# A change to a kernel

A Trainium2 kernel in raw Bass. Each change is traced through the code before it is run; then its result is given, and at the end why.

## The inputs

From the reference program:

~~~python
kernel_name = 'mk_gnn_preln_d2_gnn_r8_b52c8a'
~~~

The reference program's inputs, by name, type and shape:

~~~text
x: float32 [6250, 128]
src: int32 [106250]
dst: int32 [106250]
edge_attr_128: float32 [106250, 128]
edge_weight: float32 [106250]
L0_gnn_W_msg: float32 [384, 128]
L0_gnn_W_self: float32 [128, 128]
L1_gnn_W1_l: float32 [128, 128]
L1_gnn_b1_l: float32 [128]
L1_gnn_W1_r: float32 [128, 128]
L1_gnn_W2_l: float32 [128, 128]
L1_gnn_b2_l: float32 [128]
L1_gnn_W2_r: float32 [128, 128]
~~~

## The kernel

This version passes the check below. Parts that the changes do not touch are left out, as marked.

~~~python
from contextlib import ExitStack
import concourse.bass as bass
from concourse import mybir
P = 128
NODES, EDGES, FEATS = 6250, 106250, 128
BLOCKS = -(-NODES // P)
USED = BLOCKS * P
TILES = 13
CHUNK = P * TILES
CHUNKS = -(-EDGES // CHUNK)
LINE = CHUNKS * TILES
ACC = (BLOCKS + 1) * P
PAD_NODE = ACC - 1
EPS = 1e-5
UNROLL = 7
STEPS = BLOCKS // UNROLL
PARTS = ((0, 4), (4, 3))
KEYS = BLOCKS
GROUP = 5
GCOLS = GROUP * KEYS
GROUPS = 20
NCHUNK = GROUPS * GROUP
BANKS = GROUPS // 2
BCOLS = 2 * GCOLS
HALF = GROUPS // 2
HNODES = HALF * GROUP
COUNTED = 63
HALVES = 2 * COUNTED
SUPER = 7
SNODES = SUPER * HNODES
SUPERS = 18
SEGMENTS = ((0, 2), (2, 4), (4, 6), (6, 7))
MIX_AT = {3: 0, 6: 1, 8: 2, 11: 3, 13: 4, 16: 5}
TURN_AT = {4: 0, 7: 1, 9: 2, 12: 3, 14: 4}
POINTS = CHUNKS * GROUPS // P
RECORD = 4
TILE = P * RECORD
USES = [range(t * P // GROUPS, min(COUNTED, ((t + 1) * P - 1) // GROUPS + 1)) for t in range(POINTS)]
TILE_AT = {0: 0, **{(-(-(t * P - GROUPS + 1) // GROUPS) - 2) // 2 * 2: t for t in range(1, POINTS)}}
assert all(c > USES[t - 2][-1] for c, t in TILE_AT.items() if t >= 2) and all(c < USES[t][0] or t == 0 for c, t in TILE_AT.items())
EDGE_WORDS = TILES * FEATS + 2 * TILES
BATCHES = (((0, 4), (4, 7), (7, 10)), ((0, 3), (3, 7), (7, 10)))
NODES_AT = (2, 0)
LATE = STEPS - 2
SCALE_1 = 2048.0
assert STEPS * UNROLL == BLOCKS and CHUNKS % 2 == 0 and CHUNKS * NCHUNK >= NODES
assert BCOLS <= 512 and SUPERS * SUPER <= HALVES and SUPERS * SNODES >= USED and SCALE_1 * P ** 0.5 < 65504
assert SUPERS % 2 == 0 and COUNTED == CHUNKS - 1 and COUNTED * NCHUNK >= USED
LINES = COUNTED * NCHUNK // (2 * GROUP * GROUP)
W_I, W_J, W_E, W_SELF, W1_L, W1_R, W2_L, W2_R = range(8)
def gnn_program(nc, x, src, dst, dst_lines, factor_lines, edges, weights, biases, out):
    f32, i32, f16 = mybir.dt.float32, mybir.dt.int32, mybir.dt.float16
    ALU = mybir.AluOpType
    ACT = mybir.ActivationFunctionType
    AX = mybir.AxisListType
    PADDED = CHUNKS * CHUNK
    x_v = x.rearrange("(t p) f -> p t f", p=P)
    src_v = src[0:PADDED].rearrange("(c p j) -> c p j", p=P, j=TILES)
    dst_v = dst[0:PADDED].rearrange("(c p j) -> c p j", p=P, j=TILES)
    edge_v = edges.rearrange("(c p) w -> c p w", p=P)
    def scratch(name, shape, dt=f32):
        return nc.dram_tensor(name, shape, dt, kind="Internal").ap()
    table = [scratch(f"h_table{n}", (USED, FEATS)) for n in range(3)]
    table_v = [t.rearrange("(t p) f -> p t f", p=P) for t in table]
    record = scratch("record", (PADDED + P, RECORD))
    node_rows = scratch("node_rows", (2, COUNTED * NCHUNK))
    inv_row = scratch("inv_row", (COUNTED * NCHUNK,))
    counts = scratch("counts", (HALVES, P, KEYS * HNODES), f16)
    ctx = ExitStack()
    ctx.enter_context(nc.allow_non_contiguous_dma(reason="a few thousand integers, once"))
    with ctx:
        def sb(name, shape, dt=f32):
            return ctx.enter_context(nc.sbuf_tensor(name, shape, dt))
        def ps(name, width=512):
            return ctx.enter_context(nc.psum_tensor(name, [P, width], f32))
        def sem(name):
            return ctx.enter_context(nc.semaphore(name))
        x_sb = sb("x_sb", [P, BLOCKS, FEATS])
        h_all = sb("h_all", [P, BLOCKS * FEATS])
        h_sb = h_all[:, :].rearrange("p (t f) -> p t f", f=FEATS)
        halves = h_all[:, :].bitcast(f16).rearrange("p (t h f) -> p t h f", t=BLOCKS, h=2)
        hT = sb("hT", [P, USED])
        ACCS, ROWS = 3 * ACC, TILES * FEATS
        GATHERED = ACCS + 3 * ROWS + 2 * EDGE_WORDS
        STAGED = KEYS * HNODES // 2
        RING = SUPER * KEYS * HNODES // 2
        POINTERS = CHUNKS * GROUPS
        REGION = max(GATHERED + 2 * STAGED, GATHERED + 2 * POINTERS + 1)
        region = sb("region", [P, REGION])
        sums_all = region[:, 0:ACCS].rearrange("p (n c) -> p n c", n=3)
        accA, accE, accN = (region[:, n * ACC:(n + 1) * ACC] for n in range(3))
        z_sb = accA[:, 0:USED].rearrange("p (t f) -> p t f", f=FEATS)
        rows = [region[:, ACCS + b * ROWS:ACCS + (b + 1) * ROWS].rearrange("p (j f) -> p j f", j=TILES) for b in range(2)]
        factor_line = region[:, ACCS + ROWS:ACCS + ROWS + LINE]
        edges_at = ACCS + 2 * ROWS
        edge_sb = [region[:, edges_at + b * EDGE_WORDS:edges_at + (b + 1) * EDGE_WORDS] for b in range(2)]
        attr = [e[:, 0:ROWS].rearrange("p (j f) -> p j f", j=TILES) for e in edge_sb]
        dst_i = [e[:, ROWS:ROWS + TILES].bitcast(i32) for e in edge_sb]
        factor = [e[:, ROWS + TILES:EDGE_WORDS] for e in edge_sb]
        hots_home = region[:, GATHERED - ROWS:GATHERED]
        onehot = hots_home.rearrange("p (j f) -> p j f", j=TILES)
        staged = [region[:, GATHERED + h * STAGED:GATHERED + (h + 1) * STAGED].bitcast(f16)
                  .rearrange("p (a d) -> p a d", a=KEYS) for h in range(2)]
        def carve(home, taken, width, dt=f32, partitions=P):
            taken[0] += width
            assert taken[0] <= home.shape[1]
            part = home[0:partitions, taken[0] - width:taken[0]]
            return part if dt is f32 else part.bitcast(dt)
        late_low, late_high = [0], [0]
        low_home, high_home = region[:, ACC:ACCS], region[:, ACCS:REGION]
        ring = [carve(high_home, late_high, RING, f16), carve(low_home, late_low, RING, f16)]
        inv_deg = [carve(low_home, late_low, SNODES) for _ in range(2)]
        deg_lines = carve(high_home, late_high, COUNTED * NCHUNK // LINES, f32, LINES)
        rest_sb = carve(high_home, late_high, UNROLL * FEATS).rearrange("p (t f) -> p t f", f=FEATS)
        in_hT, in_accN, in_hots, in_staged = [0], [0], [0], [0]
        src_line, prev_line, work_a, work_b = (carve(hT, in_hT, LINE, i32) for _ in range(4))
        dst_line = carve(hT, in_hT, LINE + 1, i32)
        part_i = [carve(hT, in_hT, LINE, i32) for _ in range(2)]
        line_now = dst_line[:, 1:LINE + 1]
        record_sb = carve(accN, in_accN, RECORD * LINE).rearrange("p (q r) -> p q r", r=RECORD)
        junk = [carve(accN, in_accN, LINE) for _ in range(2)]
        iota_i = carve(accN, in_accN, GCOLS + 1, i32)
        iota_step_i = carve(accN, in_accN, P, i32)
        point_first_i = carve(accN, in_accN, POINTS, i32)
        part_i32 = carve(accN, in_accN, 1, i32)
        point_first, line_lo, in_line, line_no, node_f, node_neg = (carve(accN, in_accN, POINTS) for _ in range(6))
        base_f, top_f = carve(accN, in_accN, CHUNKS, f32, 1), carve(accN, in_accN, CHUNKS, f32, 1)
        span_i = carve(accN, in_accN, CHUNKS, i32, 1)
        below_f = carve(accN, in_accN, POINTS)
        dst_parts = [carve(hots_home, in_hots, LINE // 2 + 1).bitcast(f16) for _ in range(2)]
        row_pick = carve(hots_home, in_hots, POINTS * P // 2).bitcast(f16).rearrange("p (t v) -> p t v", v=P)
        iota_step = carve(hots_home, in_hots, P // 2).bitcast(f16)
        staged_home = region[:, GATHERED:REGION]
        group_size = carve(staged_home, in_staged, POINTERS, f32, 1)
        below_row = carve(staged_home, in_staged, POINTERS + 1, f32, 1)
        GW = GCOLS + 1 + P
        GHOTS, OWN = 2 * GROUPS, 2
        in_h = [0]
        ghot_all = carve(h_all, in_h, GROUPS * GW // 2, f16)
        tile_raw = carve(h_all, in_h, TILE)
        tile_words = tile_raw.rearrange("p (e r) -> p e r", r=RECORD)
        tiles = [carve(h_all, in_h, TILE).rearrange("p (r k) -> p r k", r=RECORD) for t in range(2)]
        own_hot = carve(h_all, in_h, NCHUNK // 2, f16)
        own_weight = carve(h_all, in_h, NCHUNK)
        node_sb = [carve(h_all, in_h, 2 * NCHUNK, f32, 1) for b in range(2)]
        sums_sb = carve(h_all, in_h, 2 * P)
        def ghot(k):
            at = k * GW
            return ghot_all[:, at:at + GCOLS], ghot_all[:, at + GCOLS + 1:at + GW]
        src_i = [sb(f"src_i{b}", [P, TILES], i32) for b in range(2)]
        dst_rel = [sb(f"dst_rel{b}", [P, TILES]) for b in range(2)]
        first_edge = sb("first_edge", [P, POINTS], i32)
        first_key = sb("first_key", [P, POINTS])
        w_sb = sb("w_sb", [P, 8, FEATS])
        bias_sb = sb("bias_sb", [P, 2, FEATS])
        iota_h = sb("iota_h", [P, GCOLS + 1], f16)
        ident = sb("ident", [P, P])
        ones = sb("ones", [P, P])
        ones_h = sb("ones_h", [P, 2], f16)
        eps_col = sb("eps_col", [P, 1])
        part_col = sb("part_col", [P, 1])
        pad_rec = sb("pad_rec", [P, RECORD])
        line_first = sb("line_first", [P, 1])
        tests = sb("tests", [1, 3])
        fast_row = sb("fast_row", [1, 1], i32)
        unsorted = sb("unsorted", [P, 1])
        line_min, line_max = sb("line_min", [P, 1]), sb("line_max", [P, 1])
        win_row = sb("win_row", [1, CHUNKS + 1, 2], i32)
        base_bc = sb("base_bc", [P, CHUNKS])
        stats = sb("stats", [P, 2 * UNROLL, 6])
        meanvar = sb("meanvar", [P, BLOCKS, 2])
        top_parts = sb("top_parts", [P, len(SEGMENTS)])
        std = sb("std", [P, BLOCKS])
        rstd = sb("rstd", [P, BLOCKS])
        shift = sb("shift", [P, BLOCKS])
        top_col = sb("top_col", [P, 1])
        top_one = sb("top_one", [1, 1])
        top_bits = sb("top_bits", [P, 1], i32)
        scale_bits = sb("scale_bits", [P, 1], i32)
        unscale = sb("unscale", [P, 1])
        mark = sb("mark", [1, 2])
        table_mark = sb("table_mark", [1, len(SEGMENTS)])
        pool_turn = sb("pool_turn", [P, 1])
        psAE, psNS = ps("psAE", 1024), ps("psNS", 1024)
        psA, psE, psN = psAE[:, 0:512], psAE[:, 512:1024], psNS[:, 0:512]
        psS = psNS[:, 512:1024]
        psW = [ps(f"psW{n}", 1024) for n in range(2)]
        psB = [psW[n // 2][:, n % 2 * 512:n % 2 * 512 + 512] for n in range(4)]
        psC = (psB, [psE, psN, psS])
        turn_bank = [psN[:, :], psS[:, :]]
        ps_nodes = psB[3][0:1, 0:2 * NCHUNK]
        ps_tile = psB[3]
        SUMS_AT = 2 * P
        ps_rest = psB[2:4]
        scaled = scale_bits[:, :].bitcast(f32)
        psL = [psW[0], psW[1], psAE, psNS]
        def below_bank(t):
            return psNS[0:1, t * P:(t + 1) * P] if t < 8 else psAE[0:1, (t - 8) * P:(t - 7) * P]
        const_in = sem("const_in")
        x_in = [sem(f"x_in{s}") for s in range(STEPS)]
        line_in = sem("line_in")
        factor_in = sem("factor_in")
        consts = sem("consts")
        v_self = sem("v_self")
        parts_i = sem("parts_i")
        parts_f = sem("parts_f")
        pads_made = sem("pads_made")
        record_made = sem("record_made")
        lines_f, picks_base = sem("lines_f"), sem("picks_base")
        unsorted_ready = sem("unsorted_ready")
        slow_self = sem("slow_self")
        record_out = sem("record_out")
        span_v, span_t = sem("span_v"), sem("span_t")
        windows = sem("windows")
        picks = sem("picks")
        lined = sem("lined")
        line_read = [sem("line_read_v"), sem("line_read_a")]
        below_v, below_t, below_ready = sem("below_v"), sem("below_t"), sem("below_ready")
        test_t = sem("test_t")
        own_made, own_read = sem("own_made"), sem("own_read")
        fast_ready = sem("fast_ready")
        RUNS = ("main", "general")
        acc_zero = [sem(f"acc_zero_{r}") for r in RUNS]
        src_in = [[sem(f"src_in_{r}{b}") for b in range(2)] for r in RUNS]
        meta_in = [[sem(f"meta_in_{r}{b}") for b in range(2)] for r in RUNS]
        rows_in = [[sem(f"rows_in_{r}{b}") for b in range(2)] for r in RUNS]
        hot_ready = [sem(f"hot_ready_{r}") for r in RUNS]
        win_done = [sem(f"win_done_{r}") for r in RUNS]
        rows_used = [sem(f"rows_used_{r}") for r in RUNS]
        rel_ready = [sem(f"rel_ready_{r}") for r in RUNS]
        added = [sem(f"added_{r}") for r in RUNS]
        turns = [sem(f"turns_{r}") for r in RUNS]
        stats_ready = [sem(f"stats_ready{p}") for p in range(2)]
        var_ready = [sem(f"var_ready{p}") for p in range(2)]
# ... lines 235 to 248 left out
        node_in = sem("node_in")
        deg_in, inv_made, inv_out = sem("deg_in"), sem("inv_made"), sem("inv_out")
        staged_n = sem("staged_n")
        counts_out = [sem(f"counts_out{h}") for h in range(2)]
        PASSES = (1, 2)
# ... lines 254 to 272 left out
        def row(t3, t):
            return t3[:, bass.ds(t, 1), :].rearrange("p a f -> p (a f)")
        def tile_parts(c):
            out, k = [], 0
            while k < GROUPS:
                t, at = divmod(c * GROUPS + k, P)
                n = min(GROUPS - k, P - at)
                out.append((t, at, k, n))
                k += n
            return out
        def pairs(engine, step):
            step(0, True, False)
            with engine.Fori(1, CHUNKS // 2 - 1) as i:
                step(i, False, False)
            step(CHUNKS // 2 - 1, False, True)
        @block.sync
        def _(sp):
# ... lines 290 to 296 left out
            def load_sources(g, b, c):
                sp.dma_start(src_i[b][:, :], src_v[bass.ds(c, 1), :, :].rearrange("a p j -> p (a j)")).then_inc(src_in[g][b], 16)
            def load_edges(g, b, c):
                sp.dma_start(edge_sb[b][:, :], edge_v[bass.ds(c, 1), :, :].rearrange("a p n -> p (a n)")).then_inc(meta_in[g][b], 16)
            def load_targets(g, b, c):
                sp.dma_start(dst_i[b], dst_v[bass.ds(c, 1), :, :].rearrange("a p j -> p (a j)")).then_inc(meta_in[g][b], 16)
# ... lines 303 to 315 left out
            for c in range(CHUNKS):
                b = c % 2
                if c + 2 < CHUNKS:
# ... lines 319 to 321 left out
                    load_edges(0, b, c + 2)
                if c < COUNTED:
                    for h in range(2):
                        sp.wait_ge(staged_n, c * BANKS + (h + 1) * (BANKS // 2))
                        sp.dma_start(counts[c * 2 + h, :, :], staged[h].rearrange("p a d -> p (a d)")).then_inc(counts_out[h], 16)
                    sp.wait_ge(node_kept, c + 1)
                    sp.dma_start(node_rows[:, c * NCHUNK:(c + 1) * NCHUNK].rearrange("(a r) n -> a r n", a=1),
                                 node_sb[b].rearrange("a (r n) -> a r n", r=2)).then_inc(node_out[b], 16)
            for b in range(2):
# ... lines 331 to 333 left out
            with sp.If(fast):
                sp.dma_start(accN[:, 0:COUNTED * NCHUNK], node_rows[0:1, :].to_broadcast([P, COUNTED * NCHUNK])).then_inc(node_in, 16)
                for h in range(2):
                    sp.wait_ge(counts_out[h], 16 * COUNTED)
                sp.dma_start(deg_lines, node_rows[1, :].rearrange("(p n) -> p n", p=LINES)).then_inc(deg_in, 16)
                def load_counts(p, k):
                    sp.dma_start(ring[k % 2].rearrange("p (c n) -> p c n", c=SUPER),
                                 counts[k * SUPER:(k + 1) * SUPER, :, :].rearrange("c p n -> p c n")).then_inc(ring_in[p][k % 2], 16)
                def load_inverse(p, k):
                    sp.dma_start(inv_deg[k % 2], inv_row[k * SNODES:(k + 1) * SNODES].rearrange("(a n) -> a n", a=1)
                                 .to_broadcast([P, SNODES])).then_inc(inv_in[p][k % 2], 16)
                sp.wait_ge(added[0], CHUNKS + 1)
                load_counts(1, 0)
                sp.wait_ge(inv_made, 2)
                sp.dma_start(inv_row.rearrange("(p n) -> p n", p=LINES), deg_lines).then_inc(inv_out, 16)
                sp.wait_ge(inv_out, 16)
                for p in PASSES:
# ... lines 351 to 355 left out
                    else:
                        sp.wait_ge(super_done[1], SUPERS - 1)
                        load_counts(2, 0)
                        sp.wait_ge(super_read[1], SUPERS + 1)
                        load_inverse(2, 0)
                        sp.wait_ge(super_done[1], SUPERS)
                        load_counts(2, 1)
                        sp.wait_ge(super_read[1], SUPERS + 2)
                        load_inverse(2, 1)
                    for k in range(2, SUPERS):
                        sp.wait_ge(super_done[p], k - 1)
                        load_counts(p, k)
                        sp.wait_ge(super_read[p], k + 1)
                        load_inverse(p, k)
            with sp.Else():
                for h in range(2):
                    sp.wait_ge(counts_out[h], 16 * COUNTED)
                for p in range(3):
                    if p == 0:
# ... lines 375 to 378 left out
                    def load_meta(b, c):
                        (load_edges if p == 0 else load_targets)(1, b, c)
# ... lines 381 to 423 left out
            def rows_of(g, b, from_table):
                for j in range(TILES):
                    pool.indirect_dma_start(
                        out=rows[b][:, j, :], out_offset=None, in_=from_table[:, :],
                        in_offset=bass.IndirectOffsetOnAxis(ap=src_i[b][:, j:j + 1], axis=0),
                    ).then_inc(rows_in[g][b], 16)
            def gather_tile(t):
                if t == 0:
                    pool.wait_ge(firsts_ready, 1)
                    pool.wait_ge(record_out, 32)
                    pool.wait_ge(h_turned[0], BLOCKS)
                else:
                    pool.wait_ge(tile_turned, t)
                pool.indirect_dma_start(
                    out=tile_raw, out_offset=None, in_=record[:, :],
                    in_offset=bass.IndirectOffsetOnAxis(ap=first_edge[:, t:t + 1], axis=0),
                ).then_inc(tile_in, 16)
# ... lines 441 to 461 left out
                def step(i, first):
                    for b in range(2):
                        pool.wait_ge(turns[1], i * 2 + (p * (CHUNKS + 1) + b + 1))
                        pool.wait_ge(src_in[1][b], i * 16 + (p * CHUNKS // 2 + 1) * 16)
                        if not first:
                            pool.wait_ge(rows_used[1], i * 2 + (p * CHUNKS + b - 1))
                        pool.tensor_tensor(pool_turn[:, :], eps_col[:, :], eps_col[:, :], ALU.add).then_inc(turns[1], 1)
                        rows_of(1, b, from_table)
# ... lines 470 to 493 left out
        def _(act):
            act.wait_ge(consts, 12)
            def deviations(p, i):
                act.wait_ge(var_ready[p], i * UNROLL + UNROLL)
                at = bass.ds(i * UNROLL, UNROLL)
                nc.scalar.activation(std[:, at], meanvar[:, at, 1], ACT.Sqrt, bias=eps_col[:, 0:1]).then_inc(std_ready[p], 1)
            def normal_rows(p, i, to):
                act.wait_ge(norm_ready[p], i + 1)
                for k in range(UNROLL):
                    t = i * UNROLL + k
                    nc.scalar.activation(row(to, t), row(x_sb, t), ACT.Relu, bias=shift[:, bass.ds(t, 1)],
                                         scale=rstd[:, bass.ds(t, 1)]).then_inc(h_ready[p], 1)
            def high_half(p, i):
                at = bass.ds(i * UNROLL, UNROLL)
                act.wait_ge(h_ready[p], i * UNROLL + UNROLL)
                nc.scalar.activation(halves[:, at, 0, :], z_sb[:, at, :], ACT.Copy,
                                     scale=SCALE_1 if p == 1 else scaled[:, 0:1]).then_inc(halves_hi[p], 1)
# ... lines 511 to 531 left out
            def keep_sums(c):
                act.wait_ge(win_done[0], c + 1)
                if c:
                    act.wait_ge(sums_turned, c)
                nc.scalar.activation(sums_sb, psA[:, 0:2 * P], ACT.Copy).then_inc(sums_kept, 1)
            def keep_tile(t):
                act.wait_ge(tile_turned, t + 1)
                if t >= 2:
                    act.wait_ge(ghot_ready, (USES[t - 2][-1] + 1) * GHOTS)
                    act.wait_ge(own_ready, (USES[t - 2][-1] + 1) * OWN)
                nc.scalar.activation(tiles[t % 2].rearrange("p r k -> p (r k)"), ps_tile, ACT.Copy).then_inc(tile_kept, 1)
            def keep_counts(c, m, lo, hi):
                act.wait_ge(counted, c * 3 + (m + 1))
                for k in range(lo, hi):
                    h, at = k // (BANKS // 2), k % (BANKS // 2) * 2 * GROUP
                    if k % (BANKS // 2) == 0 and c:
                        act.wait_ge(counts_out[h], c * 16)
                    nc.scalar.activation(staged[h][:, :, at:at + 2 * GROUP], psC[(c + m) % 2][k - lo][:, 0:BCOLS].rearrange("p (d a) -> p a d", a=KEYS),
                                         ACT.Copy).then_inc(staged_n, 1)
            def keep_nodes(c, m):
                act.wait_ge(counted, c * 3 + (m + 1))
                if c >= 2:
                    act.wait_ge(node_out[c % 2], c // 2 * 16)
                nc.scalar.activation(node_sb[c % 2], ps_nodes, ACT.Copy).then_inc(node_kept, 1)
            for c in range(CHUNKS):
                keep_sums(c)
                if c == COUNTED:
                    break
                if c == 0:
# ... lines 561 to 597 left out
        def _(pe):
# ... lines 599 to 602 left out
            def turn(p, lo, hi):
                for s in range(lo, hi):
                    for q, (at, width) in enumerate(PARTS):
                        first = s * UNROLL + at
                        pe.wait_ge(h_ready[p], first + width)
                        if s:
                            pe.wait_ge(hT_ready[p], first + width - UNROLL)
                        for n in range(width):
                            last = nc.tensor.transpose(turn_bank[q][:, n * P:(n + 1) * P], (h_sb if p == 0 else z_sb)[:, first + n, :], ident[:, :])
                        last.then_inc(h_turned[p], width)
            TERMS = {0: ((accA, W_J), (accE, W_E), (accN, W_I)),
                     1: ((hT, W1_R), (accA, W1_L)), 2: ((hT, W2_R), (accA, W2_L))}
            def products(s, q, terms, bank):
                at, width = PARTS[q]
                for n in range(width):
                    columns = slice((s * UNROLL + at + n) * P, (s * UNROLL + at + n + 1) * P)
                    for k, (frm, w) in enumerate(terms):
                        last = nc.tensor.matmul(bank[:, n * FEATS:(n + 1) * FEATS], frm[:, columns], w_sb[:, w, :],
                                                start=(k == 0), stop=(k == len(terms) - 1))
                return last
            def mix(p, s):
                for q, (at, width) in enumerate(PARTS):
                    if s:
                        pe.wait_ge(mix_read[p], (s - 1) * UNROLL + at + width)
                    products(s, q, TERMS[p], psB[q]).then_inc(mixed[p], width)
# ... lines 628 to 650 left out
            for s in range(STEPS):
                for q, (at, width) in enumerate(PARTS):
                    if s >= 2:
                        pe.wait_ge(own_read, (s - 2) * UNROLL + at + width)
                    for n in range(width):
                        t = s * UNROLL + at + n
                        last = nc.tensor.matmul(psB[s % 2 * 2 + q][:, n * FEATS:(n + 1) * FEATS], hT[:, t * P:(t + 1) * P], w_sb[:, W_SELF, :],
                                                start=True, stop=True)
                    last.then_inc(own_made, width)
            pe.wait_ge(own_read, BLOCKS)
            pe.wait_ge(fast_ready, 1)
            def sum_kind(n, lhs):
                for j in range(TILES):
                    last = nc.tensor.matmul(psA[:, n * P:(n + 1) * P], lhs(j), onehot[:, j, :], start=(j == 0), stop=(j == TILES - 1))
                return last
            def node_sums(c):
                pe.wait_ge(own_ready, (c + 1) * OWN)
                if c:
                    pe.wait_ge(node_kept, c)
                nc.tensor.matmul(ps_nodes[:, 0:NCHUNK], ones[:, 0:1], own_weight, start=True, stop=True)
                nc.tensor.matmul(ps_nodes[:, NCHUNK:2 * NCHUNK], ones_h[:, 0:1], own_hot,
                                 start=True, stop=True)
            def both_of(b, j):
                at, apart = ACCS + b * ROWS + j * FEATS, 2 * ROWS + b * (EDGE_WORDS - ROWS)
                return region[:, at:at + 2 * apart].rearrange("p (n f) -> p n f", n=2)[:, :, 0:FEATS]
            def turn_sums(c):
                pe.wait_ge(sums_kept, c + 1)
                for n in range(2):
                    last = nc.tensor.transpose(psA[:, SUMS_AT + n * P:SUMS_AT + (n + 1) * P], sums_sb[:, n * P:(n + 1) * P], ident[:, :])
                last.then_inc(sums_turned, 1)
            def turn_tile(t):
                pe.wait_ge(tile_rel, t + 1)
                for r in range(RECORD):
                    last = nc.tensor.transpose(ps_tile[:, r * P:(r + 1) * P], tile_words[:, :, r], ident[:, :])
                last.then_inc(tile_turned, 1)
            def sum_chunk(c):
                b = c % 2
                pe.wait_ge(meta_in[0][b], (c // 2 + 1) * 16)
                pe.wait_ge(hot_ready[0], c + 1)
                pe.wait_ge(rows_in[0][b], (c // 2 + 1) * (16 * TILES))
                for j in range(TILES):
                    done = nc.tensor.matmul(psA[:, 0:2 * P].rearrange("p (n f) -> p n f", n=2), onehot[:, j, :], both_of(b, j),
                                            start=(j == 0), stop=(j == TILES - 1))
                done.then_inc(win_done[0], 1)
# ... lines 695 to 711 left out
            for c in range(CHUNKS):
                sum_chunk(c)
                if c == COUNTED:
                    turn_sums(c)
                    break
                if c == 0:
                    turn_tile(0)
                for m, (lo, hi) in enumerate(BATCHES[c % 2]):
# ... lines 720 to 722 left out
                    if c and c in TILE_AT and m == 1:
                        pe.wait_ge(staged_n, c * BANKS + BATCHES[0][0][1])
                        turn_tile(TILE_AT[c])
            pe.wait_ge(staged_n, COUNTED * BANKS)
            pe.wait_ge(node_kept, COUNTED)
            fast = pe.value_load(fast_row[0:1, 0:1], min_val=0, max_val=1)
            def mix_first():
                for s in range(STEPS + 2):
                    if s < STEPS:
                        pe.wait_ge(sums_ready[0], s + 1)
                        for q, (at, width) in enumerate(PARTS):
                            if s >= 2:
                                pe.wait_ge(mix_read[0], (s - 2) * UNROLL + at + width)
                            products(s, q, TERMS[0], psB[s % 2 * 2 + q]).then_inc(mixed[0], width)
                    if 2 <= s < LATE + 2:
                        turn(1, s - 2, s - 1)
                pe.wait_ge(mix_read[0], BLOCKS)
            def sum_super(p, k):
                r = k % 2
                pe.wait_ge(ring_in[p][r], (k // 2 + 1) * 16)
                pe.wait_ge(super_read[p], k + 1)
                tiles = ring[r].rearrange("p (c a d) -> p c a d", c=SUPER, a=KEYS)
                for a in range(BLOCKS):
                    if a % UNROLL == 0 and k == 0:
                        pe.wait_ge(halves_lo[p], a // UNROLL + 1)
                    for n in range(2):
                        last = nc.tensor.matmul((psA, psE)[r][:, 0:SNODES].rearrange("p (c d) -> p c d", c=SUPER), halves[:, a, n, :], tiles[:, :, a, :],
                                                start=(a == 0 and n == 0), stop=(a == BLOCKS - 1 and n == 1))
                last.then_inc(super_done[p], 1)
            with pe.If(fast):
                pe.wait_ge(added[0], CHUNKS + 1)
                mix_first()
                for p in PASSES:
                    for k in range(SUPERS):
                        sum_super(p, k)
                        if k == 0:
# ... lines 759 to 762 left out
                            pe.wait_ge(hT_ready[p], BLOCKS)
                        if k in MIX_AT:
                            pe.wait_ge(super_read[p], -(-(MIX_AT[k] + 1) * UNROLL * P // SNODES) + 2)
                            mix(p, MIX_AT[k])
                        if k == SUPERS - 2:
                            for q in range(2):
                                products(STEPS - 1, q, TERMS[p][:1], ps_rest[q]).then_inc(rested[p], 1)
                        if p == 1 and k in TURN_AT:
                            turn(2, TURN_AT[k], TURN_AT[k] + 1)
                    if p == 1:
                        turn(2, 5, 6)
                    pe.wait_ge(super_read[p], SUPERS + 2)
                    for q, (at, width) in enumerate(PARTS):
                        pe.wait_ge(mix_read[p], (STEPS - 2) * UNROLL + at + width)
# ... lines 777 to 785 left out
                def sum_window(p, b):
                    sums = [(0, lambda j: rows[b][:, j, :])] + [(1, lambda j: attr[b][:, j, :])] * (p == 0) + [(2, lambda j: ones[:, :])] * (p < 2)
                    for n, lhs in sums:
                        last = sum_kind(n, lhs)
                    return last
# ... lines 791 to 797 left out
                            def window():
                                pe.reg_add(wins, wins, 1)
                                count = pe.snap(wins, min_val=1, max_val=3 * CHUNKS * BLOCKS)
                                pe.wait_ge(rows_in[1][b], (i + (p * CHUNKS // 2 + 1)) * (16 * TILES))
                                if p == 0:
                                    pe.wait_ge(meta_in[1][b], (i + 1) * 16)
                                pe.wait_ge(hot_ready[1], count)
                                return sum_window(p, b)
# ... lines 806 to 826 left out
        def _(dve):
            chain = [0]
            def settle(instruction):
                chain[0] += 1
                instruction.then_inc(v_self, 1)
                dve.wait_ge(v_self, chain[0])
            def stats_of(p, s):
                if s >= 2:
                    dve.wait_ge(var_ready[p], (s - 1) * UNROLL)
                for t in range(s * UNROLL, (s + 1) * UNROLL):
                    nc.vector.bn_stats(stats[:, t % (2 * UNROLL), :], x_sb[:, t, :]).then_inc(stats_ready[p], 1)
                dve.wait_ge(stats_ready[p], (s + 1) * UNROLL)
                for t in range(s * UNROLL, (s + 1) * UNROLL):
                    nc.vector.bn_aggr(meanvar[:, t, :], stats[:, t % (2 * UNROLL), :]).then_inc(var_ready[p], 1)
            def scales_of(p, s):
                at = slice(s * UNROLL, (s + 1) * UNROLL)
                dve.wait_ge(std_ready[p], s + 1)
                settle(nc.vector.reciprocal(rstd[:, at], std[:, at]))
                nc.vector.scalar_tensor_tensor(out=shift[:, at], in0=meanvar[:, at, 0], scalar=-1.0, in1=rstd[:, at],
                                               op0=ALU.mult, op1=ALU.mult).then_inc(norm_ready[p], 1)
# ... lines 847 to 872 left out
            nc.vector.tensor_reduce(line_min[:, :], line_now, AX.X, ALU.min).then_inc(span_v, 1)
            nc.vector.tensor_reduce(line_max[:, :], line_now, AX.X, ALU.max).then_inc(span_v, 1)
            nc.vector.tensor_scalar(work_b, src_line, P - 1, None, ALU.bitwise_and).then_inc(parts_i, 1)
            settle(nc.vector.tensor_scalar(work_a, src_line, P.bit_length() - 1, None, ALU.arith_shift_right))
# ... lines 877 to 879 left out
            dve.wait_ge(span_t, 2)
            for to, at, op in ((base_f, 0, ALU.min), (top_f, P, ALU.max)):
                nc.vector.tensor_reduce(to[:, :], psS[0:1, at:at + P].rearrange("a (c n) -> a c n", n=2), AX.X, op).then_inc(span_v, 1)
            dve.wait_ge(span_v, 4)
            settle(nc.vector.tensor_scalar(top_f[:, :], top_f[:, :], float(NODES - 1), None, ALU.min))
            nc.vector.memset(win_row[:, CHUNKS:, :], 0).then_inc(windows, 1)
            nc.vector.tensor_scalar(win_row[:, 0:CHUNKS, 1], base_f[:, :], 0.0, float(NODES - 1), ALU.max, ALU.min).then_inc(windows, 1)
            settle(nc.vector.tensor_tensor(span_i[:, :], top_f[:, :], base_f[:, :], ALU.subtract))
            settle(nc.vector.tensor_scalar(span_i[:, :], span_i[:, :], P.bit_length() - 1, None, ALU.arith_shift_right))
            nc.vector.tensor_scalar(win_row[:, 0:CHUNKS, 0], span_i[:, :], 0, BLOCKS, ALU.max, ALU.min).then_inc(windows, 1)
            dve.wait_ge(span_t, 3)
            nc.vector.tensor_copy(base_bc[:, :], psN[:, 0:CHUNKS]).then_inc(windows, 1)
# ... lines 892 to 901 left out
            settle(nc.vector.scalar_tensor_tensor(out=in_line[:, :], in0=line_no[:, :], scalar=float(LINE), in1=in_line[:, :],
                                                  op0=ALU.mult, op1=ALU.add))
            nc.vector.tensor_scalar(first_edge[:, :], in_line[:, :], float(EDGES), 0.0, ALU.min, ALU.max).then_inc(firsts_ready, 1)
            nc.vector.tensor_copy(below_f[:, :], in_line[:, :]).then_inc(below_v, 1)
            nc.vector.memset(below_row[:, POINTERS:], float(EDGES)).then_inc(below_ready, 1)
            dve.wait_ge(below_t, POINTS)
            for lo, hi, bank in ((0, 8 * P, psNS), (8 * P, POINTERS, psAE)):
                nc.vector.tensor_scalar(below_row[:, lo:hi], bank[0:1, 0:hi - lo], float(EDGES), 0.0, ALU.min, ALU.max).then_inc(below_ready, 1)
            dve.wait_ge(below_ready, 3)
            settle(nc.vector.tensor_tensor(junk[0], line_now, dst_line[:, 0:LINE], ALU.is_lt))
            nc.vector.tensor_reduce(unsorted[:, :], junk[0], AX.X, ALU.max).then_inc(unsorted_ready, 1)
            settle(nc.vector.tensor_tensor(group_size[:, :], below_row[:, 1:POINTERS + 1], below_row[:, 0:POINTERS], ALU.subtract))
            settle(nc.vector.tensor_reduce(tests[0:1, 0:1], group_size[:, :], AX.X, ALU.max))
            dve.wait_ge(windows, 4)
            settle(nc.vector.tensor_reduce(tests[0:1, 2:3], win_row[:, 0:CHUNKS, 0], AX.X, ALU.max))
            dve.wait_ge(test_t, 1)
            settle(nc.vector.tensor_reduce(tests[0:1, 1:2], psE[0:1, 0:P], AX.X, ALU.max))
            for n, most in enumerate((float(P), 0.0, 0.0)):
                settle(nc.vector.tensor_scalar(tests[0:1, n:n + 1], tests[0:1, n:n + 1], most, None, ALU.is_le))
            nc.vector.tensor_reduce(fast_row[:, :], tests[0:1, :], AX.X, ALU.min).then_inc(fast_ready, 1)
            for s in range(STEPS):
                for q, (at, width) in enumerate(PARTS):
                    x_part = x_sb[:, s * UNROLL + at:s * UNROLL + at + width, :].rearrange("p t f -> p (t f)")
                    dve.wait_ge(own_made, s * UNROLL + at + width)
                    nc.vector.tensor_tensor(x_part, x_part, psB[s % 2 * 2 + q][:, 0:width * FEATS], ALU.add).then_inc(own_read, width)
            def keep_turned(p, lo, hi):
                for i in range(lo, hi):
                    for q, (at, width) in enumerate(PARTS):
                        dve.wait_ge(h_turned[p], i * UNROLL + (at + width))
                        nc.vector.tensor_copy(hT[:, (i * UNROLL + at) * P:(i * UNROLL + at + width) * P],
                                              turn_bank[q][:, 0:width * P]).then_inc(hT_ready[p], width)
            next_more, next_base = dve.alloc_register("next_more"), dve.alloc_register("next_base")
            def load_window(c):
                _, (more, base) = nc.values_load_multi_w_load_instructions(
                    win_row[0:1, bass.ds(c, 1), :].rearrange("a c n -> a (c n)"), engines=[dve.engine], min_val=0, max_val=NODES - 1,
                    skip_runtime_bounds_check_because="both were clamped to these bounds when the row was written")
                dve.reg_mov(next_more, more)
                dve.reg_mov(next_base, base)
            def relative(g, b, c, pair):
                dve.wait_ge(meta_in[g][b], pair * 16 + 16)
                nc.vector.tensor_scalar(dst_rel[b][:, :], dst_i[b], base_bc[:, bass.ds(c, 1)], None,
                                        ALU.subtract).then_inc(rel_ready[g], 1)
            def build_hots(g, b, weighted=True):
                for j in range(TILES):
                    last = nc.vector.tensor_scalar(onehot[:, j, :], iota_h[:, 0:P], dst_rel[b][:, j:j + 1],
                                                   factor[b][:, j:j + 1] if weighted else None, ALU.is_equal,
                                                   *([ALU.mult] if weighted else []))
                last.then_inc(hot_ready[g], 1)
            def node_hots(c):
                if c:
                    dve.wait_ge(node_kept, c)
                for t, at, k, n in tile_parts(c):
                    shape = [P, n, GROUP]
                    last = nc.vector.tensor_tensor(own_hot[:, k * GROUP:(k + n) * GROUP].rearrange("p (k n) -> p k n", n=GROUP),
                                                   iota_h[:, 0:GCOLS:KEYS].unsqueeze(1).to_broadcast(shape),
                                                   tiles[t % 2][:, 1, at:at + n].unsqueeze(2).to_broadcast(shape), ALU.is_equal)
                last.then_inc(own_ready, 1)
            def node_weights(c):
                dve.wait_ge(own_ready, c * OWN + 1)
                for t, at, k, n in tile_parts(c):
                    hot, weight = (o[:, k * GROUP:(k + n) * GROUP].rearrange("p (k n) -> p k n", n=GROUP) for o in (own_hot, own_weight))
                    last = nc.vector.tensor_tensor(weight, hot, tiles[t % 2][:, 3, at:at + n].unsqueeze(2).to_broadcast([P, n, GROUP]), ALU.mult)
                last.then_inc(own_ready, 1)
            def relate_tile(t):
                dve.wait_ge(tile_in, (t + 1) * 16)
                nc.vector.tensor_scalar(tile_words[:, :, 0:2], tile_words[:, :, 0:2], first_key[:, t:t + 1], None, ALU.subtract).then_inc(tile_rel, 1)
            def count_groups(c):
                def record_of(k, r):
                    t, at = divmod(c * GROUPS + k, P)
                    return tiles[t % 2][:, r, at:at + 1]
# ... lines 972 to 989 left out
            def window_base(c):
                _, (base,) = nc.values_load_multi_w_load_instructions(
                    win_row[0:1, c, 1:2], engines=[dve.engine], min_val=0, max_val=NODES - 1,
                    skip_runtime_bounds_check_because="it was clamped to these bounds when the row was written")
                return base
            def add_sums(c, base):
                dve.wait_ge(sums_turned, c + 1)
                if c == 0:
                    dve.wait_ge(acc_zero[0], 2)
                dve.wait_ge(added[0], c + 1)
                to = sums_all[:, 0:2, bass.ds(base, P)]
                nc.vector.tensor_tensor(to, to, psA[:, SUMS_AT:SUMS_AT + 2 * P].rearrange("p (n f) -> p n f", n=2), ALU.add).then_inc(added[0], 1)
            for c in range(CHUNKS):
# ... lines 1003 to 1007 left out
                if c in TILE_AT:
                    relate_tile(TILE_AT[c])
                if c < COUNTED:
                    count_groups(c)
                base = window_base(c)
# ... lines 1013 to 1016 left out
            def low_half(p, i):
                at = bass.ds(i * UNROLL, UNROLL)
                dve.wait_ge(halves_hi[p], i + 1)
                nc.vector.scalar_tensor_tensor(out=halves[:, at, 1, :], in0=z_sb[:, at, :], scalar=SCALE_1 if p == 1 else scaled[:, 0:1],
                                               in1=halves[:, at, 0, :], op0=ALU.mult, op1=ALU.subtract).then_inc(halves_lo[p], 1)
            def weigh_own(s):
                columns = slice(s * UNROLL * P, (s + 1) * UNROLL * P)
                nc.vector.tensor_tensor(accN[:, columns], accN[:, columns], hT[:, columns], ALU.mult).then_inc(sums_ready[0], 1)
            def first_rows():
                for s in range(STEPS + 2):
                    if s < STEPS:
                        for q, (at, width) in enumerate(PARTS):
                            x_part = x_sb[:, s * UNROLL + at:s * UNROLL + at + width, :].rearrange("p t f -> p (t f)")
                            dve.wait_ge(mixed[0], s * UNROLL + at + width)
                            nc.vector.tensor_tensor(x_part, x_part, psB[s % 2 * 2 + q][:, 0:width * FEATS], ALU.add).then_inc(mix_read[0], width)
                    if 1 <= s <= STEPS:
                        scales_of(1, s - 1)
# ... lines 1034 to 1040 left out
            def bias_of(p, width):
                return bias_sb[:, p - 1, :].unsqueeze(1).to_broadcast([P, width, FEATS])
            def mixed_rows(p, s):
                for q, (at, width) in enumerate(PARTS):
                    t = s * UNROLL + at
                    dve.wait_ge(mixed[p], t + width)
                    nc.vector.tensor_tensor(z_sb[:, t:t + width, :], psB[q][:, 0:width * FEATS].rearrange("p (t f) -> p t f", f=FEATS),
                                            bias_of(p, width), ALU.add).then_inc(mix_read[p], width)
            def keep_rest(p):
                for q, (at, width) in enumerate(PARTS):
                    dve.wait_ge(rested[p], q + 1)
                    nc.vector.tensor_tensor(rest_sb[:, at:at + width, :], ps_rest[q][:, 0:width * FEATS].rearrange("p (t f) -> p t f", f=FEATS),
                                            bias_of(p, width), ALU.add).then_inc(rest_kept[p], 1)
            def last_rows(p):
                for q, (at, width) in enumerate(PARTS):
                    t = (STEPS - 1) * UNROLL + at
                    dve.wait_ge(rest_kept[p], q + 1)
                    dve.wait_ge(mixed[p], t + width)
                    nc.vector.tensor_tensor(z_sb[:, t:t + width, :], psB[q][:, 0:width * FEATS].rearrange("p (t f) -> p t f", f=FEATS),
                                            rest_sb[:, at:at + width, :], ALU.add).then_inc(mix_read[p], width)
            def keep_sums(p, k):
                dve.wait_ge(inv_in[p][k % 2], (k // 2 + 1) * 16)
                dve.wait_ge(super_done[p], k + 1)
                nc.vector.scalar_tensor_tensor(out=accA[:, k * SNODES:(k + 1) * SNODES], in0=(psA, psE)[k % 2][:, 0:SNODES],
                                               scalar=1.0 / SCALE_1 if p == 1 else unscale[:, 0:1], in1=inv_deg[k % 2],
                                               op0=ALU.mult, op1=ALU.mult).then_inc(super_read[p], 1)
            def soft_max_of(lo, hi):
                dve.wait_ge(mix_read[2], hi * UNROLL)
                nc.vector.tensor_reduce(shift[:, lo * UNROLL:hi * UNROLL], z_sb[:, lo * UNROLL:hi * UNROLL, :], AX.X, ALU.max,
                                        negate=True).then_inc(soft_max, 1)
            def output(n, lo, hi):
                dve.wait_ge(soft_ln, n + 1)
                at = slice(lo * UNROLL, hi * UNROLL)
                nc.vector.tensor_tensor(shift[:, at], shift[:, at], std[:, at], ALU.subtract).then_inc(soft_shift, 1)
                dve.wait_ge(soft_shift, n + 1)
                with dve.Fori(lo, hi) as i:
                    for k in range(UNROLL):
                        t = i * UNROLL + k
                        nc.vector.scalar_tensor_tensor(out=row(z_sb, t), in0=row(z_sb, t), scalar=shift[:, bass.ds(t, 1)],
                                                       in1=row(x_sb, t), op0=ALU.add, op1=ALU.add).then_inc(out_ready, 1)
            def top_of(n):
                lo, hi = SEGMENTS[n]
                dve.wait_ge(h_ready[2], hi * UNROLL)
                nc.vector.tensor_reduce(top_parts[:, n:n + 1], z_sb[:, lo * UNROLL:hi * UNROLL, :].rearrange("p t f -> p (t f)"),
                                        AX.X, ALU.max).then_inc(top_v, 1)
            dve.wait_ge(fast_ready, 1)
            fast = dve.value_load(fast_row[0:1, 0:1], min_val=0, max_val=1)
            settled = chain[0]
            with dve.If(fast):
# ... lines 1090 to 1092 left out
                dve.wait_ge(deg_in, 16)
                nc.vector.tensor_scalar(deg_lines, deg_lines, 1.0, None, ALU.max).then_inc(inv_made, 1)
                dve.wait_ge(inv_made, 1)
                nc.vector.reciprocal(deg_lines, deg_lines).then_inc(inv_made, 1)
                for p in PASSES:
                    nc.vector.memset(mark[:, p - 1:p], 0.0).then_inc(super_read[p], 2)
                first_rows()
                parts = len(SEGMENTS)
                for p in PASSES:
                    for k in range(SUPERS):
                        keep_sums(p, k)
                        if k == 0:
                            keep_turned(p, LATE if p == 1 else STEPS - 1, STEPS)
                        if k in MIX_AT:
                            s = MIX_AT[k]
                            mixed_rows(p, s)
                            if p == 2 and s % 2 == 1:
# ... lines 1110 to 1112 left out
                            if p == 1 and s and s % 2 == 0:
                                top_of(s // 2 - 1)
                        if k == SUPERS - 2:
                            keep_rest(p)
                        if p == 1 and k in TURN_AT:
                            keep_turned(2, TURN_AT[k], TURN_AT[k] + 1)
                    if p == 1:
                        keep_turned(2, 5, 6)
# ... lines 1121 to 1128 left out
                    dve.wait_ge(top_v, parts)
                    nc.vector.tensor_reduce(top_col[:, :], top_parts[:, :], AX.X, ALU.max).then_inc(top_v, 1)
                    dve.wait_ge(top_t, 1)
                    nc.vector.tensor_reduce(top_one[:, :], psB[0][0:1, 0:P], AX.X, ALU.max).then_inc(top_v, 1)
                    dve.wait_ge(top_t, 2)
                    nc.vector.tensor_scalar(top_bits[:, :].bitcast(f32), psB[0][:, 0:1], 2.0 ** -60, None, ALU.max).then_inc(top_v, 1)
                    dve.wait_ge(top_v, parts + 3)
                    nc.vector.tensor_scalar(top_bits[:, :], top_bits[:, :], 0x7F800000, None, ALU.bitwise_and).then_inc(top_v, 1)
# ... lines 1137 to 1142 left out
            with dve.Else():
# ... lines 1144 to 1156 left out
                            def build():
                                dve.wait_ge(rel_ready[1], dve.snap(wins, min_val=0, max_val=3 * CHUNKS * BLOCKS) + 1)
                                build_hots(1, b, p == 0)
                            def add(at, last_window=False):
                                dve.reg_add(wins, wins, 1)
                                count = dve.snap(wins, min_val=1, max_val=3 * CHUNKS * BLOCKS)
                                dve.wait_ge(win_done[1], count)
                                dve.wait_ge(acc_zero[1], (3, 5, 6)[p])
                                dve.wait_ge(added[1], count)
                                to = sums_all[:, lo:hi:by, bass.ds(at, P)]
                                if last_window:
                                    nc.vector.memset(mark[:, :], 0.0).then_inc(rows_used[1], 1)
                                nc.vector.tensor_tensor(to, to, psA[:, 0:3 * P].rearrange("p (n f) -> p n f", n=3)[:, lo:hi:by, :], ALU.add).then_inc(added[1], 1)
                            def at(w):
                                return nc.s_assert_within(base + w * P, 0, USED, skip_runtime_bounds_check_because=
                                                          "the last window starts at or below the chunk's greatest destination")
# ... lines 1173 to 1190 left out
                segment_sums(1)
                nc.vector.tensor_scalar(accN[:, 0:USED], accN[:, 0:USED], 1.0, None, ALU.max).then_inc(slow_self, 1)
                dve.wait_ge(slow_self, 1)
                nc.vector.reciprocal(accN[:, 0:USED], accN[:, 0:USED]).then_inc(slow_self, 1)
# ... lines 1195 to 1207 left out
def kernel(x, src, dst, edge_attr_128, edge_weight, L0_gnn_W_msg, L0_gnn_W_self, L1_gnn_W1_l, L1_gnn_b1_l,
# ... lines 1209 to 1212 left out
    def padded(a, rows, value=0):
        a = np.asarray(a)
        full = np.full((rows,) + a.shape[1:], value, a.dtype)
        full[:a.shape[0]] = a
        return full
# ... lines 1218 to 1220 left out
    before = np.concatenate([np.zeros(1, lines.dtype), lines[:-1, -1]])
    w_msg = np.asarray(L0_gnn_W_msg)
    factors = padded(edge_weight, edges)
    arrays = {
# ... lines 1225 to 1228 left out
        "factor_lines": factors.reshape(P, LINE),
        "edges": np.concatenate([padded(edge_attr_128, edges).reshape(-1, TILES * FEATS), dst_padded.view(np.float32).reshape(-1, TILES),
                                 factors.reshape(-1, TILES)], axis=1),
        "weights": np.stack([w_msg[:P], w_msg[P:2 * P], w_msg[2 * P:], np.asarray(L0_gnn_W_self)]
                            + [np.asarray(w).T for w in (L1_gnn_W1_l, L1_gnn_W1_r, L1_gnn_W2_l, L1_gnn_W2_r)]),
        "biases": np.ascontiguousarray(np.broadcast_to(np.stack([np.asarray(L1_gnn_b1_l), np.asarray(L1_gnn_b2_l)]), (P, 2, FEATS))),
    }
    nc = bacc.Bacc("TRN2", target_bir_lowering=False, num_devices=1)
    aps = [nc.dram_tensor(k, a.shape, mybir.dt.from_np(a.dtype), kind="ExternalInput").ap() for k, a in arrays.items()]
    out = nc.dram_tensor("out", (BLOCKS * P, FEATS), mybir.dt.float32, kind="ExternalOutput").ap()
# ... lines 1239 to 1242 left out
~~~

## The check

Each version is built for the chip and then run in the instruction-level simulator with its race detector on. The run must end, and the outputs must be finite and agree with the reference within bounds. A version can fail by a data race, a semaphore race, a deadlock, NaN or inf, wrong values, a read of memory that it has not written, or a refusal by the build. The simulator fills memory that was never written with NaN and refuses most reads of bytes that still belong to an earlier tile.

## Change 1, to the kernel above

~~~diff
--- before.py
+++ after.py
@@ -26,12 +26,12 @@
 HNODES = HALF * GROUP
 COUNTED = 63
 HALVES = 2 * COUNTED
-SUPER = 7
+SUPER = 9
 SNODES = SUPER * HNODES
-SUPERS = 18
+SUPERS = 14
 SEGMENTS = ((0, 2), (2, 4), (4, 6), (6, 7))
-MIX_AT = {3: 0, 6: 1, 8: 2, 11: 3, 13: 4, 16: 5}
-TURN_AT = {4: 0, 7: 1, 9: 2, 12: 3, 14: 4}
+MIX_AT = {2: 0, 4: 1, 6: 2, 8: 3, 10: 4, 12: 5}
+TURN_AT = {3: 0, 5: 1, 7: 2, 9: 3, 11: 4}
 POINTS = CHUNKS * GROUPS // P
 RECORD = 4
 TILE = P * RECORD
@@ -85,7 +85,7 @@
         STAGED = KEYS * HNODES // 2
         RING = SUPER * KEYS * HNODES // 2
         POINTERS = CHUNKS * GROUPS
-        REGION = max(GATHERED + 2 * STAGED, GATHERED + 2 * POINTERS + 1)
+        REGION = max(GATHERED + 2 * STAGED, GATHERED + 2 * POINTERS + 1, ACCS + RING)
         region = sb("region", [P, REGION])
         sums_all = region[:, 0:ACCS].rearrange("p (n c) -> p n c", n=3)
         accA, accE, accN = (region[:, n * ACC:(n + 1) * ACC] for n in range(3))
@@ -110,8 +110,8 @@
         low_home, high_home = region[:, ACC:ACCS], region[:, ACCS:REGION]
         ring = [carve(high_home, late_high, RING, f16), carve(low_home, late_low, RING, f16)]
         inv_deg = [carve(low_home, late_low, SNODES) for _ in range(2)]
-        deg_lines = carve(high_home, late_high, COUNTED * NCHUNK // LINES, f32, LINES)
-        rest_sb = carve(high_home, late_high, UNROLL * FEATS).rearrange("p (t f) -> p t f", f=FEATS)
+        deg_lines = carve(low_home, late_low, COUNTED * NCHUNK // LINES, f32, LINES)
+        rest_sb = sb("rest_sb", [P, UNROLL, FEATS])
         in_hT, in_accN, in_hots, in_staged = [0], [0], [0], [0]
         src_line, prev_line, work_a, work_b = (carve(hT, in_hT, LINE, i32) for _ in range(4))
         dst_line = carve(hT, in_hT, LINE + 1, i32)
~~~

### Trace

1. The diff, hunk by hunk.
 - Hunk 1: `SUPER = 9`, so `SNODES` goes from 350 to 450, and `SUPERS = 14`. New `MIX_AT` and `TURN_AT` tables shift the PE and DVE schedule around `super_done`, `super_read`, `mixed` and `h_turned`. PSUM psA and psE receive 450 columns.
 - Hunk 2: `REGION` gains the candidate `ACCS + RING`.
 - Hunk 3: `deg_lines` moves from `high_home` to `low_home`, and `rest_sb` becomes an SBUF tensor of its own. `ring` and `inv_deg` change size through `RING` and `SNODES`.

2. Constants and asserts. BLOCKS = 49, USED = 6272, ACC = 6400, HNODES = 50, HALVES = 126. SUPERS*SUPER = 14*9 = 126, which meets `SUPERS * SUPER <= HALVES`. SUPERS*SNODES = 6300, which is at least 6272. SUPERS is even. The last `keep_sums` writes accA 5850:6300, inside 6400. `load_counts` for k = 13 reads counts[117:126], and the inverse row is read up to 6300 = COUNTED*NCHUNK. All are in bounds.

3. Is 450 columns legal for a matmul? A bank holds 512 fp32, and `(psA, psE)[r][:, 0:SNODES]` starts at a bank start, because psAE is split at 512. 450 fits in one bank, as the Trainium skill's PSUM page requires. The two supers alternate between banks, and `pe.wait_ge(super_read[p], k + 1)` stands for reads through k-2 on top of the initial 2: for k = 2 it asks 3, meaning read 0 is finished. This closes.

4. Carving. ROWS = 1664, EDGE_WORDS = 1690, ACCS = 19200, GATHERED = 19200+4992+3380 = 27572. The old REGION is max(27572+2450, 27572+2561) = 30133. RING = 9*49*50/2 = 11025, so ACCS+RING = 30225 wins. `high_home` is 11025 words and ring[0] takes exactly that. `low_home` is 12800 words: ring[1] 11025, two `inv_deg` 900, `deg_lines` 6300/126 = 50 (LINES = 6300//50 = 126), which makes 11975. The assert in `carve` passes.

5. SBUF total in bytes. x_sb, h_all and hT take 3*25088 = 75264 and region takes 120900, giving 196164. Adding rest_sb 3584, w_sb 4096, bias 1024, iota_h 492, ident and ones 1024 gives 206384. src_i and dst_rel add 208, first_edge and first_key 80, win_row 520, base_bc 256, stats 336, meanvar 392, and std, rstd and shift 588, giving 208764. The tiny tensors add about 124, giving 208888. The usable size is about 208 KiB = 212992, so roughly 4 KiB remain, enough for small padding of about twenty tiny tensors. No refusal is seen.

6. Does the new mixing schedule wait for something that comes later? At k = 2 the wait is ceil(896/450)+2 = 4, which is 2 plus reads 0 and 1; both supers have been issued. At k = 6 it is ceil(2688/450)+2 = 8, reads 0 to 5. At k = 12 it is ceil(5376/450)+2 = 14, reads 0 to 11. PE never asks for a read whose super it has not issued.
 DVE walks the same tables in the same order: `keep_sums`, `mixed_rows`, `keep_rest`, `keep_turned`. `mixed_rows` 5 overwrites accA 4480:5376 after `keep_sums` has written through 5850, and later sums start at 5850, so no later sum lands in a mixed column. At k = 12, PE issues mix 5, then the rest products into psB[2:4], and DVE follows that order.
 `TURN_AT` puts step 0 at k = 3 after its mix at k = 2, and step 4 at k = 11 after its mix at k = 10. hT is rewritten only after the mix that reads it, since the transpose follows on PE. No cycle appears in the printed lines.

7. `rest_sb` as a separate tensor: `keep_rest` writes both parts (4 then 3 rows), `last_rows` waits `rest_kept[p] >= q + 1`, and the shape [P, 7, 128] equals the earlier rearranged view. Its operands are VectorE-legal, with one PSUM input. This closes.

8. Where does `deg_lines` now live? `low_home` starts at region column 6400. ring[1] occupies 6400:17425, inv_deg 17425:17875 and 17875:18325, and `deg_lines` 18325:18375 on partitions 0 to 125. accN is region 12800:19200, so `deg_lines` covers accN columns 5525:5575. Earlier it was at 19200+8575 = 27775:27825, inside `staged`, clear of accN.

9. Is accN live at that time? In the fast branch the sync engine issues:
 `sp.dma_start(accN[:, 0:COUNTED * NCHUNK], node_rows[0:1, :].to_broadcast(...)).then_inc(node_in, 16)`
 which writes accN 0:6300, region 12800:19100, on all 128 partitions. It then waits only on `counts_out[h] >= 16 * COUNTED`, and issues
 `sp.dma_start(deg_lines, node_rows[1, :]...).then_inc(deg_in, 16)`.
 The second DMA writes 18325:18375 on partitions 0 to 125, inside the first one's destination. Could `counts_out` order them? Those increments come from stores of `staged` to `counts`, issued in the chunk loop before the accN load, so they say nothing about `node_in`. No wait on `node_in` stands between the two DMAs.

10. Could the shared sync queue order them? The Trainium skill's DMA page says that placing two DMAs on the same queue or engine does not order them: a completion semaphore must be waited for by the issuer. Here the destinations overlap with different data (row 0 against row 1), so this is an unordered write against write in SBUF on every run of the fast branch.

11. Do later accesses also collide? `weigh_own` multiplies accN in place, and its s = 6 block covers 5376:6272, which contains 5525:5575. The term `(accN, W_I)` feeds `mix_first`. Meanwhile DVE applies max and `reciprocal` to `deg_lines`, and sync stores it to `inv_row` after `inv_made >= 2`. Even with a lucky order, either the node weights of nodes 5525 to 5574 hold clamped reciprocals of other nodes' degrees, or the inverse degrees are spoiled. `first_rows` is partly left out, as are three lines before the `deg_in` wait; a DVE wait there could not order two DMAs already issued by sync.

12. Do ring[1] and inv_deg overlap accN dangerously too? They did so before, and `load_counts(1, 0)` uses ring[0] in high_home, which no longer shares anything with `deg_lines`. The loads of ring[1] and `inv_deg` are partly in left-out lines 351 to 355. Nothing is concluded from them, and they are not needed.

13. Weighing. The build, bounds, PSUM widths and schedule close. The first fault met is the pair of overlapping, unordered DMA writes to accN 5525:5575, whatever the schedule. Wrong values would follow behind it, but the race detector sees the race first. The forecast is a data race.

Verdict before the run: it fails with a data race (chance of passing: 3 in 100).

### Result

The version failed with a data race.

~~~text
RaceCondition: Single-core race (core 0)
WRITE(region) without proper synchronization with prior op WRITE(region) that updates node_in to 16, but this WRITE only waited on node_in >= 0. Both are SDMA packets (numbered per (queue, engine) ring, over the whole run, in the order their producers registered them): prior is packets on HWDGE queue of SP (qSPDynamicHW) engines 0,1,2,3,4,5,6,7,8,9,10,11,12,13,14,15 (#339 on engine 0); current is packets on HWDGE queue of SP (qSPDynamicHW) engines 0,1,2,3,4,5,6,7,8,9,10,11,12,13 (#340 on engine 0): the two DMAs spray these bytes over their engines differently (or the simulator does not know wh [cut]
Prior Instruction I-727 :  SP DMACopy out=[dt.float32@region_set+12800:[[30225, 128], [1, 6300]]] in=[dt.float32@node_rows_set:[[0, 128], [1, 6300]]] queue=qSPDynamicHW mode=Copy oob_is_err=True cce_op=AluOpType.bypass single_packet=False ant_dge_precooked=True  update:S[node_in]+=16
Current Instruction I-730 :  SP DMACopy wait:S[counts_out1]>=1008 out=[dt.float32@region_set+18325:[[30225, 126], [1, 50]]] in=[dt.float32@node_rows_set+6300:[[50, 126], [1, 50]]] queue=qSPDynamicHW mode=Copy oob_is_err=True cce_op=AluOpType.bypass single_packet=False ant_dge_precooked=True  update:S[deg_in]+=16
~~~

## Trying a fix

Step 9 found this. Prior I-727 is the `accN` load at region+12800, updating `node_in`; current I-730 is the `deg_lines` load at region+18325, waiting only on `counts_out1`. Carving `deg_lines` from `low_home` caused it. It needs words outside `accN` and both rings: its own tensor.

~~~diff
--- before.py
+++ after.py
@@ -111,5 +111,5 @@
         ring = [carve(high_home, late_high, RING, f16), carve(low_home, late_low, RING, f16)]
         inv_deg = [carve(low_home, late_low, SNODES) for _ in range(2)]
-        deg_lines = carve(low_home, late_low, COUNTED * NCHUNK // LINES, f32, LINES)
+        deg_lines = sb("deg_lines", [LINES, COUNTED * NCHUNK // LINES])[:, :]
         rest_sb = sb("rest_sb", [P, UNROLL, FEATS])
         in_hT, in_accN, in_hots, in_staged = [0], [0], [0], [0]
~~~

The 50 words per partition leave `region`, so neither the `accN` load nor `weigh_own` nor `load_counts(1, 0)` touches them, and `inv_made` and `inv_out` keep their order. The cost is 200 bytes against roughly 4 KiB left by step 5. The remaining risk is that `inv_deg` and `ring[1]` reach later `accN` columns, 4625 to 5525 and up to 4625; their first loads rest on left-out waits, which likely cover the whole first mix. Chance of passing: 86 in 100.

The patched version passed the check.

The pass confirms that separate bytes for `deg_lines` remove the overlap, and that the check finds nothing behind it; the patched version was not run on a chip. The patch cures the fault, adds no wait and keeps every part of the change except the home of `deg_lines` in `low_home`. It gives up 200 bytes per partition. The forecast's remark on the first loads of `inv_deg` and `ring[1]` was a guess at left-out lines, and those waits remain unseen.

## Why change 1 failed

The deciding rule stands in the Trainium skill's DMA page: one queue does not order the writes of two DMAs; the second must be issued after a wait for the first one's completion semaphore. Before the change no such wait was needed, because `deg_lines` was carved from `high_home`, at 27775, outside `accN`.

A chip would be harmed too. In either landing order, one of the two rows destroys 50 words of the other on 126 partitions, while `weigh_own` and the reciprocal both use them (not run).

The trace in hindsight. The forecast of the trace was right. Steps 8 to 10 decided it, and they hold. Step 11's spoiled values are a second effect of the same overlap, not run; the patched version has separate bytes. Its pass also settles the doubts of steps 3 to 7 for the check: 450 columns, the shifted tables, the separate `rest_sb` and the space total, with 200 bytes more per partition. Step 12 left `ring[1]` and `inv_deg` open because lines were left out; the check raised nothing there. Step 6 rested on printed lines only.

To carry over. When a carved buffer moves to another home because a neighbour grew, compute its new offset and list every view over those bytes that is live then. If two DMAs write them, look for an order that starts from the first one's completion semaphore, by a wait of the issuer or through another engine, since a shared queue does not order their writes. Such an order is enough only if the first contents are no longer needed; here both rows are in use, so they need separate bytes.
